# A change to a kernel

A Trainium2 kernel in raw Bass. Each change is traced through the code before it is run; then its result is given, and at the end why.

## The inputs

From the reference program:

~~~python
kernel_name = 'mk_gnn_resnorm_d4_gnn_r8_68a773'
~~~

The reference program's inputs, by name, type and shape:

~~~text
x: float32 [6250, 128]
src: int32 [106250]
dst: int32 [106250]
edge_type_8: int32 [106250]
edge_weight: float32 [106250]
L0_gnn_coef1: float32 [8, 4]
L0_gnn_bases1: float32 [4, 128, 128]
L0_gnn_loopw1: float32 [128, 128]
L0_gnn_bias1: float32 [128]
L0_gnn_coef2: float32 [8, 4]
L0_gnn_bases2: float32 [4, 128, 128]
L0_gnn_loopw2: float32 [128, 128]
L0_gnn_bias2: float32 [128]
L0_gnn_coef3: float32 [8, 4]
L0_gnn_bases3: float32 [4, 128, 128]
L0_gnn_loopw3: float32 [128, 128]
L0_gnn_bias3: float32 [128]
L1_gnn_W: float32 [128, 256]
L1_gnn_b: float32 [128]
L2_gnn_w1: float32 [8, 128, 128]
L2_gnn_sl1: float32 [128, 128]
L2_gnn_b1: float32 [128]
L2_gnn_w2: float32 [8, 128, 128]
L2_gnn_sl2: float32 [128, 128]
L2_gnn_b2: float32 [128]
L3_gnn_W: float32 [128, 256]
L3_gnn_b: float32 [128]
~~~

## The kernel

This version passes the check below. Parts that the changes do not touch are left out, as marked.

~~~python
import concourse.bass as bass
from concourse import mybir
from contextlib import ExitStack
F32 = mybir.dt.float32
BF16 = mybir.dt.bfloat16
I32 = mybir.dt.int32
ALU = mybir.AluOpType
ACT = mybir.ActivationFunctionType
AX = mybir.AxisListType
DVE = mybir.EngineType.DVE
SP = mybir.EngineType.SP
D = 128
# ... lines 13 to 16 left out
WIN = 16
KEYS = WIN * N_RELS
HALF = 8
RING = 2 * HALF
BLOCKS = 8
BLOCK = 104
TILES = BLOCKS * BLOCK
TURNS = TILES // RING
# ... lines 25 to 29 left out
NP = CHUNKS * CHUNK
# ... lines 31 to 33 left out
PARTS = 3
# ... lines 35 to 37 left out
BUCKET = 64
BUCKETS = NP // BUCKET
# ... lines 40 to 48 left out
BLOCK_EDGES = HALF * D
BLOCKS_OF = NP // D
PAD_BUCKET = -(-N_NODES // BUCKET)
NATURAL = KEYS + WIN
THRESHOLDS = NATURAL + D
# ... lines 54 to 74 left out
def edge_passes(eng, P, more, before, turn, opened=None, moved=None):
# ... lines 76 to 133 left out
def build(nc, x, x_cols, src, src_cols, dst, etype, weight_cols, coefs, bases, loops, rel_ws, mean_ws, biases, mean_biases, out):
    with ExitStack() as ctx:
# ... lines 136 to 139 left out
        def sem(name):
            return ctx.enter_context(nc.semaphore(name))
# ... lines 142 to 159 left out
        posT = sb("posT", [D, TILES])
# ... lines 161 to 176 left out
        ones = sb("ones", [128, 128])
# ... lines 178 to 182 left out
        zero = sb("zero", [128, 2 * BLOCKS_OF])
# ... lines 184 to 202 left out
        work = sb("work", [D, 2 * N_RELS * HALF * WIN])
# ... lines 204 to 206 left out
        block_hot = work[:, 0:2 * HALF * 2 * BLOCKS_OF].rearrange("p (h s w b) -> p h s w b", h=2, s=HALF, w=2)
        dst_f, type_f = (hT[0:BLOCK, n * BLOCKS * D:(n + 1) * BLOCKS * D].rearrange("p (c e) -> p c e", e=D) for n in range(2))
        off_i, bucket_i = dst_i, type_i
        bucket_of = edges_i[0:BUCKETS, 0:2, 0:BLOCK_EDGES // 2]
        bucket_hot = ring[0:BUCKETS, RING * D:RING * D + BLOCK_EDGES]
        ranked = ring[0:BUCKETS, RING * D + BLOCK_EDGES:RING * D + 2 * BLOCK_EDGES]
        run = sb("run", [D, BLOCK_EDGES])
        before = run[:, 0:HALF * BUCKETS].rearrange("p (s b) -> p s b", b=BUCKETS)
        starts_of = sb("starts_of", [D, RING])
        total = sb("total", [D, BUCKETS])
        below = sb("below", [D, BUCKETS])
# ... lines 218 to 230 left out
        past = work[0:BUCKETS, 0:2 * GROUPS].rearrange("p (n g) -> p n g", n=2)
# ... lines 232 to 249 left out
        std = sb("std", [128, 4, SUB])
        rstd = sb("rstd", [128, 4, SUB])
        SUM = [bank("sum0"), bank("sum1")]
        MSG = [bank("msg0"), bank("msg1")]
        LIN = [bank("lin0"), bank("lin1")]
        IOTA = bank("iota_ps")
        AGG = bank("agg")
# ... lines 257 to 262 stand in the diff
        weights_in, late_weights_in = sem("weights_in"), sem("late_weights_in")
        dve_step = sem("dve_step")
        src_cast, key_set, low_set = sem("src_cast"), sem("key_set"), sem("low_set")
        turned_in = sem("turned_in")
        tables_set = sem("tables_set")
        row_read = sem("row_read")
        passes_set = sem("passes_set")
# ... lines 270 to 273 left out
        evacuated = [sem(f"evacuated{q}") for q in range(4)]
        messaged = [sem(f"messaged{h}") for h in range(2)]
        added = sem("added")
        pass_moved = sem("pass_moved")
        waits_passed = sem("waits_passed")
        window_set = sem("window_set")
        win_in = [sem(f"win_in{q}") for q in range(4)]
# ... lines 281 to 287 stand in the diff
        off_in = [sem(f"off_in{h}") for h in range(2)]
        near_ready = [sem(f"near_ready{h}") for h in range(2)]
        expanded = [sem(f"expanded{q}") for q in range(4)]
        lanes_set = sem("lanes_set")
        hot_ready = [sem(f"hot_ready{h}") for h in range(2)]
        counted = [sem(f"counted{h}") for h in range(2)]
        counts_closed, share_set = sem("counts_closed"), sem("share_set")
# ... lines 295 to 335 left out
        def apart(eng):
            eng.sem_inc(waits_passed, 1)
# ... lines 338 to 348 left out
        def _(sp):
# ... lines 350 to 418 left out
            with sp.Fori(0, P) as p:
# ... lines 420 to 426 left out
                with sp.Fori(0, TURNS) as i:
                    k = sp.snap(count(P, p, 0, i))
                    for h in range(2):
# ... lines 430 to 433 left out
                        for s in range(HALF):
# ... lines 435 to 437 left out
                            sp.dma_start(win_rows[:, HALF * h + s, :],
                                         tables[(l - 1) % 2][bass.ds(starts[s], WIN), :]).then_inc(win_in[q], 16)
# ... lines 440 to 463 left out
        def _(pool):
            nc.gpsimd.memset(ident[:, :], 0.0).then_inc(consts_set, 1)
            nc.gpsimd.memset(ones[:, :], 1.0).then_inc(consts_set, 1)
# ... lines 467 to 489 left out
            nc.gpsimd.memset(zero[:, :], 0.0).then_inc(lanes_set, 1)
# ... lines 491 to 495 left out
            for l, layer in enumerate(LAYERS):
                r, m = REL_BEFORE[l], MEAN_BEFORE[l]
                if layer["kind"] == MEAN:
                    if m == 0:
# ... lines 500 to 503 left out
                        with pool.Fori(0, P) as p:
# ... lines 505 to 518 left out
                            pool.sem_inc(all_scattered, 1)
# ... lines 520 to 554 left out
                with pool.Fori(0, P) as p:
                    pool.sem_inc(pass_opened, 1)
                    k = pool.snap(count(P, p, r, 0))
                    for i in range(TURNS):
                        for h in range(2):
                            pool.wait_ge(summed[2 * h + 1], k + (i + 1))
                            apart(pool)
                            for s in range(HALF * h, HALF * (h + 1)):
                                if s == RING - 1 and i % QUAD == QUAD - 1:
                                    continue
                                nc.gpsimd.indirect_dma_start(
                                    out=rows_in[:, s, :], out_offset=None, in_=rows_of[:, :],
                                    in_offset=bass.IndirectOffsetOnAxis(ap=srcT_i[:, i * RING + s:i * RING + s + 1], axis=0),
                                ).then_inc(gathered[s], 16)
                    with pool.If(p < more):
                        pool.wait_ge(summed[3], count(P, p, r, TURNS) + 1)
                        apart(pool)
                        for h in range(2):
                            pool.inc_swdge_sem(gathered[HALF * h:HALF * (h + 1)], [gathers(s) for s in range(HALF * h, HALF * (h + 1))],
                                               mode="sub")
        @block.scalar
        def _(act):
            act.sem_inc(evacuated[2], 1)
            act.sem_inc(evacuated[3], 1)
            act.sem_inc(own_kept, 2)
            act.sem_inc(pos_kept, 1)
            act.sem_inc(acc_set, 2)
            act.sem_inc(x_kept, 2)
            for j in range(2):
                act.sem_inc(rows_dma[j], 16)
# ... lines 585 to 591 left out
            act.activation(srcT[:, :], srcT_i, ACT.Copy).then_inc(src_cast, 1)
            for n, (tile, banks) in enumerate(((keyT, SUM), (offT, MSG))):
                for b in range(2):
                    act.wait_ge(turned_in, 2 * n + b + 2)
                    act.activation(tile[:, b * 4 * BLOCK:(b + 1) * 4 * BLOCK], banks[b][:, 0:4 * BLOCK],
                                   ACT.Copy).then_inc(tables_set, 1)
            act.wait_ge(turned_in, 6)
            act.activation(coef[:, :, :, :].rearrange("p n r b -> p (n r b)"), AGG[:, 0:3 * N_RELS * N_BASES],
                           ACT.Copy).then_inc(tables_set, 1)
# ... lines 601 to 605 left out
            def keep_x(stage, c, bank):
                act.wait_ge(back_turned, c + (stage * CHUNKS + 5))
                act.activation(xT[:, held(c)], bank[:, 0:blocks_of(c) * D], ACT.Copy).then_inc(x_kept, 1)
# ... lines 609 to 615 left out
            P = act.value_load(passes[0:1, 0:1], min_val=1, max_val=MAX_PASSES)
            more = act.value_load(passes[0:1, 1:2], min_val=0, max_val=MAX_PASSES - 1)
            for l, layer in enumerate(LAYERS):
                rel = layer["kind"] == REL
                r = REL_BEFORE[l]
                if rel:
                    chunk_loop(act, lambda c, j, n: start_acc(layer, c, j))
                    def keep_pos(i):
                        act.wait_ge(pos_summed, i + (r * TURNS + 2))
                        act.activation(posT[:, bass.ds(i * HALF + r * (TURNS * HALF), HALF)], AGG[:, 0:HALF], ACT.Copy)\
                           .then_inc(pos_kept, 1)
                    def evacuate_ranking(i, k):
                        evacuate(i, k)
                        keep_pos(i)
                    def evacuate(i, k):
                        for h in range(2):
                            act.wait_ge(messaged[h], k + 1)
                            for q in (2 * h, 2 * h + 1):
                                act.wait_ge(summed[q], k + 1 + q % 2)
                                act.activation(
                                    sums[:, h, :, 4 * (q % 2):4 * (q % 2) + 4, :].rearrange("p r t v -> p t r v"),
                                    SUM[q % 2][:, :].rearrange("p (t r v) -> p t r v", t=4, v=WIN),
                                    ACT.Copy).then_inc(evacuated[q], 1)
                else:
                    m = MEAN_BEFORE[l]
                    def keep_own(c, n):
                        act.wait_ge(own_turned, n + (c + 1))
                        act.activation(hT[:, cols(c)], SUM[c % 2][:, :], ACT.Copy).then_inc(own_kept, 1)
                    def tags(k, i):
                        for q in range(4):
                            four = bass.ds(i * RING + 4 * q, 4)
                            act.wait_ge(scattered[q], k * 64 + OPENED)
                            act.activation(scat[:, 4 * q:4 * q + 4, D], srcT[:, four], ACT.Copy)
                            act.activation(scat[:, 4 * q:4 * q + 4, D + 1], dstT[:, four], ACT.Copy).then_inc(tagged[q], 1)
                            if q % 2:
                                weigh_blocks(q // 2, k, i)
                    def weigh_blocks(h, k, i):
                        act.wait_ge(blocks_set[h], k + 1)
                        for t in range(HALF):
                            e = i * RING + HALF * h + t
                            last = act.activation(block_hot[:, h, t, 1, :], block_hot[:, h, t, 0, :], ACT.Copy,
                                                  scale=wgtT[:, e:e + 1])
                        last.then_inc(hot_ready[h], 1)
# ... lines 659 to 671 left out
                if not layer["norm"]:
                    def rows_out(c, j, n, end):
                        if is_chunk(c - 1):
# ... lines 675 to 677 left out
                            act.activation(rows[:, 1 - j, 0:held_by, :].rearrange("p k d -> p (k d)"), LIN[1 - j][:, 0:held_by * D],
                                           ACT.Copy).then_inc(rows_ready, 1)
# ... lines 680 to 689 left out
                def norm_step(c, j, n, end):
                    if is_chunk(c - 2):
                        deviate(c - 2, j)
                    if is_chunk(c - 3):
                        store(act, l, c - 3, 1 - j)
                        if not last_layer:
                            keep_x(n_norm, c - 3, AGG)
# ... lines 697 to 703 left out
        def _(pe):
            for q in (1, 3):
                pe.sem_inc(summed[q], 1)
            pe.sem_inc(lent_placed, 1)
            for h in range(2):
                pe.sem_inc(messaged[h], 1)
            for q in range(4):
                pe.sem_inc(expanded[q], 1)
            for h in range(2):
                pe.sem_inc(counted[h], 1)
            pe.sem_inc(pos_summed, 1)
            pe.sem_inc(grouped, DEEP)
            pe.sem_inc(turned, 2)
            pe.sem_inc(back_turned, 4)
            pe.wait_ge(consts_set, 8)
            def turn_table(tile, banks):
                for b in range(2):
                    for c in range(4):
                        last = nc.tensor.transpose(banks[b][:, c * BLOCK:(c + 1) * BLOCK], tile[:, 4 * b + c, :],
                                                   ident[0:BLOCK, 0:BLOCK])
                    last.then_inc(turned_in, 1)
# ... lines 725 to 736 left out
            nc.tensor.matmul(AGG[:, 0:3 * N_RELS * N_BASES], ones[0:1, :], coef_row[:, :],
                             start=True, stop=True).then_inc(turned_in, 1)
            def back(layer, c, j):
# ... lines 740 to 742 left out
                for s in range(blocks_of(c)):
                    last = nc.tensor.transpose(AGG[:, s * D:(s + 1) * D], rows[:, j, s, :], ident[:, :])
                last.then_inc(back_turned, 1)
# ... lines 746 to 753 left out
            nc.tensor.matmul(AGG[0:CHUNKS, 0:BLOCK], begun_last[:, :], ident[0:BLOCK, 0:BLOCK],
                             start=True, stop=True).then_inc(round_ends_in, 1)
            pe.wait_ge(chunk_rounds_found, 1)
            nc.tensor.matmul(AGG[0:1, 0:CHUNKS], chunk_round[:, :], ident[0:CHUNKS, 0:CHUNKS],
# ... lines 758 to 761 left out
            for l, layer in enumerate(LAYERS):
                rel = layer["kind"] == REL
                r = REL_BEFORE[l]
                if rel:
                    if l == 2:
                        pe.wait_ge(totals_set, 1)
                        pe.wait_ge(pos_kept, 2 * TURNS + 1)
                        nc.tensor.matmul(AGG[:, 0:BUCKETS], ones[0:BUCKETS, :], total[0:BUCKETS, :],
# ... lines 770 to 783 left out
                    if layer["lin"] < 3:
                        W = mix_w
                        pe.wait_ge(part, layer["lin"] + 1)
                    else:
                        W = rel_w[:, layer["lin"] - 3, :, :]
                    if l == 2:
                        pe.wait_ge(past_set, 1)
                        nc.tensor.matmul(AGG[:, 0:2 * GROUPS], ones[0:BUCKETS, :], past.rearrange("p n g -> p (n g)"),
                                         start=True, stop=True).then_inc(past_in, 1)
                        pe.wait_ge(chunk_found, 1)
                        nc.tensor.matmul(AGG[0:1, 0:CHUNKS], chunk_col[:, 1:2], ident[0:CHUNKS, 0:CHUNKS],
                                         start=True, stop=True).then_inc(chunk_turned, 1)
                    def opened(p):
# ... lines 797 to 803 stand in the diff
                                                    start=True, stop=True)
                        last.then_inc(pos_summed, 1)
                    def messages_ranking(i, k):
                        messages(i, k)
                        sum_pos(i)
                    def messages(i, k):
                        gathers_there = pe.snap((i * 3 + 2) // QUAD * 16 + (gathers(RING - 1) * r + 16))
                        lent_there = pe.snap((k + 1) // QUAD * 16 + 1)
                        for h in range(2):
                            for q in (2 * h, 2 * h + 1):
                                pe.wait_ge(onehot_ready[q], k + 1)
                                pe.wait_ge(evacuated[(q + 2) % 4], k + 1)
                                for t in range(4):
# ... lines 817 to 821 left out
                                    last = nc.tensor.matmul(SUM[q % 2][:, t * KEYS:(t + 1) * KEYS], rows_in[:, 4 * q + t, :],
                                                            onehot[:, 4 * q + t, :], start=True, stop=True)
                                last.then_inc(summed[q], 1)
                            for q in (2 * h, 2 * h + 1):
                                pe.wait_ge(evacuated[q], k + 1 + h)
                            pe.wait_ge(added, k * RING + HALF * h + HALF)
                            for n in range(N_RELS):
                                last = nc.tensor.matmul(MSG[h][:, 0:HALF * WIN], W[:, n, :],
                                                        sums[:, h, n, :, :].rearrange("p t v -> p (t v)"),
                                                        start=(n == 0), stop=(n == N_RELS - 1))
                            last.then_inc(messaged[h], 1)
                else:
                    pe.wait_ge(x_kept, 2 + CHUNKS * NORM_BEFORE[l])
                    m = MEAN_BEFORE[l]
                    def own_rows(c, n):
# ... lines 837 to 842 left out
                        for s in range(SUB):
                            at = c * CHUNK + s * D
                            last = nc.tensor.matmul(rows_of[:, s * D:(s + 1) * D], xT[:, at:at + D], mean_wT[:, m, 0, :],
                                                    start=False, stop=(s == SUB - 1))
                        last.then_inc(own_turned, 1)
                    def expand(i, k):
                        for h in range(2):
                            for q in (2 * h, 2 * h + 1):
# ... lines 851 to 853 left out
                                for t in range(4):
                                    e = (4 * (q % 2) + t) * D
                                    last = nc.tensor.matmul(MSG[q % 2][:, t * D:(t + 1) * D], nearT[h][:, e:e + D],
                                                            win_rows[:, 4 * q + t, :], start=True, stop=True)
                                last.then_inc(expanded[q], 1)
                        for h in range(2):
                            pe.wait_ge(hot_ready[h], k + 1)
                            for t in range(HALF):
                                last = nc.tensor.matmul(COUNTED[:, 0:2 * BLOCKS_OF], onehot[:, HALF * h + t, :],
                                                        block_hot[:, h, t, :, :].rearrange("p w b -> p (w b)"),
                                                        start=False, stop=False)
                            last.then_inc(counted[h], 1)
                    pe.wait_ge(folded, 3)
                    if m == 0:
                        pe.wait_ge(rows_ready, 4 + CHUNKS * l)
                        nc.tensor.matmul(COUNTED[:, 0:2 * BLOCKS_OF], ident[:, :], zero[:, :], start=True, stop=False)
# ... lines 870 to 875 left out
                        nc.tensor.matmul(COUNTED[:, 0:2 * BLOCKS_OF], ident[:, :], zero[:, :],
# ... lines 877 to 884 left out
                    def add_up(i, n):
                        x0 = pe.snap(sweeps * (m * GROUPS) + n * DEEP)
                        for g in range(DEEP):
# ... lines 888 to 895 left out
                            for t in range(GROUP):
                                row = group_in[:, g, t, 0:D] if m == 0 else gather_in[:, g, t, :]
                                last = nc.tensor.matmul(MSG[b][:, at * D:(at + 1) * D], row, hots[b][:, at, t, :],
                                                        start=(t == 0), stop=(t == GROUP - 1))
                            last.then_inc(grouped, 1)
                def mix_sums(c, j):
# ... lines 902 to 904 left out
                    for s in range(blocks_of(c)):
                        at = c * CHUNK + s * D
                        last = nc.tensor.matmul(LIN[j][:, s * D:(s + 1) * D], acc[:, at:at + D], mean_wT[:, m, 1, :],
                                                start=True, stop=True)
                    last.then_inc(turned, 1)
                def turn(c, j):
                    pe.wait_ge(y_ready, c + (r * CHUNKS + 1))
                    pe.wait_ge(rows_ready, c + (l * CHUNKS + 3))
                    for s in range(blocks_of(c)):
                        last = nc.tensor.transpose(LIN[j][:, s * D:(s + 1) * D], y[:, j, s * D:(s + 1) * D], ident[:, :])
                    last.then_inc(turned, 1)
# ... lines 916 to 925 left out
                if rel:
                    edge_passes(pe, P, more, r, messages, opened)
                    if l == 1:
                        pe.wait_ge(pos_kept, TURNS + 1)
                        pe.wait_ge(lows_set, 1)
                        for b in range(2):
                            if b:
                                pe.wait_ge(lows_read, b)
                            nc.tensor.matmul(AGG[:, 0:4 * BLOCK], ones[0:BLOCK, :], lows[:, b * 4 * BLOCK:(b + 1) * 4 * BLOCK],
# ... lines 935 to 942 left out
        @block.vector
        def _(dve):
            steps_done = [0]
            def link(ins):
                steps_done[0] += 1
                ins.then_inc(dve_step, 1)
# ... lines 949 to 954 stand in the diff
                dve.sem_inc(near_ready[h], 1)
                dve.sem_inc(bucket_used[h], 1)
            dve.sem_inc(group_added, DEEP)
            dve.sem_inc(all_scattered, 1)
            flat = "p c e -> p (c e)"
            dve.wait_ge(dst_in, 16)
            link(nc.vector.tensor_copy(dst_f[:, :, :], dst_i[:, :, :]))
            link(nc.vector.tensor_reduce(low[:, :], dst_f[:, :, :], AX.X, ALU.min))
            link(nc.vector.scalar_tensor_tensor(type_f[:, :, :].rearrange(flat), dst_f[:, :, :].rearrange(flat), FAR,
                                                dst_f[:, :, :].rearrange(flat), ALU.is_lt, ALU.mult))
# ... lines 965 to 969 left out
            for c in range(BLOCKS):
                ins = nc.vector.tensor_scalar(dst_f[:, c, :], dst_f[:, c, :], low[:, c:c + 1], None, ALU.subtract)
            link(ins)
            dve.wait_ge(turned_in, 1)
            link(nc.vector.tensor_reduce(span_row[:, 0:1], LIN[0][0:1, 0:BLOCK], AX.X, ALU.max))
            for n, more in enumerate((WIN, 0)):
                ins = nc.vector.tensor_scalar(span_i[:, n:n + 1], span_row[:, 0:1], float(more), None, ALU.add)
            link(ins)
            for b in range(2):
                ins = nc.vector.tensor_copy(first_window[:, b * 4 * BLOCK:(b + 1) * 4 * BLOCK], MSG[b][0:1, 0:4 * BLOCK])
            ins.then_inc(row_read, 1)
# ... lines 981 to 984 left out
            nc.vector.scalar_tensor_tensor(type_f[:, :, :].rearrange(flat), dst_f[:, :, :].rearrange(flat), float(N_RELS),
                                           type_f[:, :, :].rearrange(flat), ALU.mult, ALU.add).then_inc(key_set, 1)
            dve.wait_ge(consts_set, 11)
            link(nc.vector.tensor_scalar(tile_i[:, :], tile_i[:, :], RING.bit_length() - 1, None, ALU.logical_shift_right))
            link(nc.vector.tensor_scalar(tile_round[:, :], tile_i[:, :], 1.0, None, ALU.add))
# ... lines 990 to 992 left out
            link(nc.vector.tensor_tensor(begun[:, :, :], begun[:, :, :], tile_round[:, :].unsqueeze(1).broadcast_to(each),
                                         ALU.mult))
            nc.vector.tensor_reduce(begun_last[:, :], begun[:, :, :], AX.X, ALU.max).then_inc(round_ends_found, 1)
            dve.wait_ge(round_ends_in, 1)
            nc.vector.tensor_reduce(chunk_round[:, :], AGG[0:CHUNKS, 0:BLOCK], AX.X, ALU.max).then_inc(chunk_rounds_found, 1)
            dve.wait_ge(round_ends_in, 2)
            nc.vector.tensor_copy(round_end[:, 1:CHUNKS + 1], AGG[0:1, 0:CHUNKS]).then_inc(round_ends_set, 1)
# ... lines 1000 to 1004 left out
            P = dve.value_load(passes[0:1, 0:1], min_val=1, max_val=MAX_PASSES)
            more = dve.value_load(passes[0:1, 1:2], min_val=0, max_val=MAX_PASSES - 1)
            for l, layer in enumerate(LAYERS):
                rel = layer["kind"] == REL
                r, m = REL_BEFORE[l], MEAN_BEFORE[l]
                if rel and layer["lin"] < 3:
# ... lines 1011 to 1018 stand in the diff
                        for e in range(N_RELS):
                            by = coef[:, n, e, b:b + 1]
                            if b == 0:
                                ins = nc.vector.tensor_scalar(mix_w[:, e, :], basis[:, n, b, :], by, None, ALU.mult)
                            else:
                                ins = nc.vector.scalar_tensor_tensor(mix_w[:, e, :], basis[:, n, b, :], by, mix_w[:, e, :],
                                                                     ALU.mult, ALU.add)
                        if b < N_BASES - 1:
                            link(ins)
                    ins.then_inc(part, 1)
                if layer["kind"] == MEAN and m == 0:
                    nc.vector.tensor_copy(window[:, :], first_window[:, :]).then_inc(window_set, 1)
                link(nc.vector.tensor_copy(IOTA[:, 0:THRESHOLDS + BUCKETS], iota[:, :]))
                if rel:
                    link(nc.vector.tensor_copy(window[:, :], first_window[:, :]))
                if l == 1:
                    dve.wait_ge(late_weights_in, 48)
                    for n in range(2):
                        ins = nc.vector.tensor_tensor(mean_wT[:, n, 0, :], mean_wT[:, n, 0, :], ident[:, :], ALU.add)
                    ins.then_inc(folded, 1)
                    nc.vector.tensor_copy(ones_bf[:, :], ones[0:PARTS, 0:D]).then_inc(folded, 1)
# ... lines 1040 to 1043 left out
                    link(nc.vector.tensor_scalar(mean_bias[:, :], bias_part_f[:, 0, :], ident[0:PARTS, 0:1], None, ALU.mult))
                    for n in range(1, PARTS):
                        ins = nc.vector.scalar_tensor_tensor(mean_bias[:, :], bias_part_f[:, n, :], ident[0:PARTS, n:n + 1],
                                                             mean_bias[:, :], ALU.mult, ALU.add)
                        link(ins)
                    nc.vector.tensor_copy(bias_parts[:, :], mean_bias[:, :]).then_inc(folded, 1)
                if l == 2:
                    dve.wait_ge(totals_in, 1)
                    link(nc.vector.tensor_copy(below[:, :], AGG[:, 0:BUCKETS]))
                    link(nc.vector.scalar_tensor_tensor(before[:, 0, :], IOTA[:, NATURAL:NATURAL + BUCKETS], lane[:, 0:1],
                                                        below[:, :], ALU.is_le, ALU.mult, accum_out=upto[:, 0:1]))
                    for n in range(2):
                        nc.vector.tensor_scalar(past[:, n, :], edge_of[0:BUCKETS, :], float(n * (GROUP * D - 1)),
                                                upto[0:BUCKETS, 0:1], ALU.add, ALU.is_ge).then_inc(group_step, 1)
                    dve.wait_ge(group_step, 2)
                    dve.sem_inc(past_set, 1)
                    dve.wait_ge(past_in, 1)
                    link(nc.vector.tensor_scalar(group_low[:, :], AGG[:, 0:GROUPS], float(BUCKET), None, ALU.mult))
                    link(nc.vector.tensor_scalar(group_begun, group_low[0:CHUNKS, :], chunk_col[:, 0:1], None, ALU.is_lt))
                    link(nc.vector.tensor_reduce(chunk_col[:, 1:2], group_begun, AX.X, ALU.add))
                    link(nc.vector.scalar_tensor_tensor(group_span[:, :], AGG[0:1, GROUPS:2 * GROUPS], float(BUCKET),
                                                        group_low[0:1, :], ALU.mult, ALU.subtract))
                    dve.sem_inc(chunk_found, 1)
                    link(nc.vector.tensor_reduce(span2[:, 0:1], group_span[:, :], AX.X, ALU.max))
                    for n, more_nodes in enumerate((SPAN, 0)):
                        ins = nc.vector.tensor_scalar(span2_i[:, n:n + 1], span2[:, 0:1], float(more_nodes), None, ALU.add)
                    link(ins)
# ... lines 1071 to 1073 left out
                    link(nc.vector.tensor_scalar(chunk_i[:, :], AGG[0:1, 0:CHUNKS], float(DEEP - 1), None, ALU.add))
                    nc.vector.tensor_scalar(group_end[:, 1:CHUNKS + 1], chunk_i[:, :], DEEP.bit_length() - 1, None,
                                            ALU.logical_shift_right).then_inc(groups_set, 1)
                    dve.wait_ge(pos_kept, 2 * TURNS + 1)
                def onehots(h, i, k):
                    dve.wait_ge(summed[2 * h + 1], k + 1)
                    each = [D, 4, KEYS]
                    for q in (2 * h, 2 * h + 1):
                        nc.vector.tensor_tensor(onehot[:, 4 * q:4 * q + 4, :], IOTA[:, 0:KEYS].unsqueeze(1).broadcast_to(each),
                                                keyT[:, bass.ds(i * RING + 4 * q, 4)].unsqueeze(2).broadcast_to(each),
                                                ALU.is_equal).then_inc(onehot_ready[q], 1)
                def adds(h, i, k):
                    _, starts = nc.values_load_multi_w_load_instructions(
                        window[0:1, bass.ds(i * RING + HALF * h, HALF)], engines=[DVE], min_val=0, max_val=NP - WIN,
                        skip_runtime_bounds_check_because="starts are destinations, held to NP - WIN on the chip")
                    dve.wait_ge(messaged[h], k + 2)
                    for s in range(HALF):
                        dve.wait_ge(added, k * RING + (RING + HALF * h + s))
                        at = bass.ds(starts[s], WIN)
                        nc.vector.tensor_tensor(acc[:, at], MSG[h][:, s * WIN:(s + 1) * WIN], acc[:, at],
                                                ALU.add).then_inc(added, 1)
                def flats():
# ... lines 1096 to 1098 left out
                    nc.vector.tensor_scalar(pad_bucket[:, :], dst_f[:, BLOCKS - 1, :], FAR / 2, float(PAD_BUCKET),
                                            ALU.is_ge, ALU.mult).then_inc(flats_step, 1)
                    dve.wait_ge(src_flat_in, 16)
                    nc.vector.tensor_scalar(bucket_i, bucket_i, BUCKET.bit_length() - 1, None,
                                            ALU.logical_shift_right).then_inc(flats_step, 1)
                    dve.wait_ge(flats_step, 3)
                    nc.vector.scalar_tensor_tensor(offT[:, PADS:TILES], pad[:, :], 0.5, offT[:, PADS:TILES],
                                                   ALU.is_lt, ALU.mult).then_inc(flats_step, 1)
                    nc.vector.scalar_tensor_tensor(srcT[:, PADS:TILES], pad[:, :], float(PAD_BUCKET * BUCKET), srcT[:, PADS:TILES],
# ... lines 1108 to 1114 stand in the diff
                def rank(i):
                    n = dve.snap(i + r * TURNS)
                    half = BLOCK_EDGES // 2
                    for h in range(2):
                        dve.wait_ge(bucket_in[h], n * 16 + 16)
# ... lines 1120 to 1138 stand in the diff
                        if t >= HALF:
                            dve.wait_ge(settle_step, done + (t - HALF + 1))
                        nc.vector.scalar_tensor_tensor(before[:, t % HALF, :], IOTA[:, THRESHOLDS:THRESHOLDS + BUCKETS],
                                                       srcT[:, bass.ds(i * RING + t, 1)], below[:, :], ALU.is_le, ALU.mult,
                                                       accum_out=starts_of[:, t:t + 1]).then_inc(settle_step, 1)
                    dve.wait_ge(settle_step, done + RING)
                    at = bass.ds(i * RING, RING)
                    nc.vector.scalar_tensor_tensor(posT[:, at], starts_of[:, :], -1.0, posT[:, at],
                                                   ALU.add, ALU.add).then_inc(settle_step, 1)
                    dve.wait_ge(settle_step, done + (RING + 1))
                def destinations():
                    for c in range(BLOCKS):
                        ins = nc.vector.tensor_scalar(lows[:, c * BLOCK:(c + 1) * BLOCK], ident[0:BLOCK, 0:BLOCK],
                                                      low[:, c:c + 1], None, ALU.mult)
                    ins.then_inc(lows_set, 1)
                    for b in range(2):
                        part_of = slice(b * 4 * BLOCK, (b + 1) * 4 * BLOCK)
                        dve.wait_ge(lows_in, b + 1)
                        nc.vector.tensor_tensor(dstT[:, part_of], offT[:, part_of], AGG[:, 0:4 * BLOCK], ALU.add).then_inc(lows_read, 1)
                    dve.wait_ge(lows_read, 2)
                    link(nc.vector.tensor_scalar(dstT, dstT, float(N_NODES - 1), None, ALU.min))
                def locate(i, k):
                    at = bass.ds(i * RING, RING)
# ... lines 1162 to 1168 left out
                    nc.vector.scalar_tensor_tensor(inside[:, :], offT[:, at], low_lane[:, 0:1], since[:, :], ALU.is_ge, ALU.mult)\
                      .then_inc(place_step, 1)
                    dve.wait_ge(place_step, done + 3)
                    nc.vector.tensor_scalar(block_of[:, :], block_i[:, :], gone[:, 0:1], None, ALU.add).then_inc(place_step, 1)
                    nc.vector.tensor_tensor(away[:, :], posT[:, at], aside[:, :], ALU.subtract).then_inc(place_step, 1)
                    dve.wait_ge(place_step, done + 5)
                    nc.vector.scalar_tensor_tensor(lane_of[:, :], block_of[:, :], -float(D), srcT[:, at], ALU.mult, ALU.add)\
                      .then_inc(place_step, 1)
                    dve.wait_ge(place_step, done + 6)
                    nc.vector.tensor_tensor(away[:, :], away[:, :], inside[:, :], ALU.mult).then_inc(place_step, 1)
                    dve.wait_ge(place_step, done + 8)
                    nc.vector.tensor_tensor(pos_i[:, at], away[:, :], aside[:, :], ALU.add).then_inc(place_set, 1)
                    nc.vector.tensor_scalar(aside[:, :], aside[:, :], float(RING * D), None, ALU.add).then_inc(place_step, 1)
                    dve.wait_ge(place_step, done + 9)
                def nears(h, k):
                    dve.wait_ge(off_in[h], k * 16 + 16)
                    dve.wait_ge(expanded[2 * h + 1], k + 1)
                    nc.vector.tensor_tensor(nearT[h], near_off[:, h, :], near_lane[0:WIN, 0:1].broadcast_to([WIN, HALF * D]),
                                            ALU.is_equal).then_inc(near_ready[h], 1)
                def source_hots(h, i, k):
                    dve.wait_ge(counted[h], k + 1)
                    each = [D, GROUP, D]
                    for q in (2 * h, 2 * h + 1):
                        nc.vector.tensor_tensor(onehot[:, 4 * q:4 * q + 4, :],
                                                IOTA[:, NATURAL:NATURAL + D].unsqueeze(1).broadcast_to(each),
                                                lane_of[:, 4 * q:4 * q + 4].unsqueeze(2).broadcast_to(each), ALU.is_equal)
                    each = [D, HALF, BLOCKS_OF]
                    nc.vector.tensor_tensor(block_hot[:, h, :, 0, :],
                                            IOTA[:, NATURAL:NATURAL + BLOCKS_OF].unsqueeze(1).broadcast_to(each),
                                            block_of[:, HALF * h:HALF * (h + 1)].unsqueeze(2).broadcast_to(each), ALU.is_equal).then_inc(blocks_set[h], 1)
                def scales(h, i, k):
                    for q in (2 * h, 2 * h + 1):
                        dve.wait_ge(expanded[q], k + 2)
                        dve.wait_ge(scattered[q], k * 64 + OPENED)
                        nc.vector.tensor_tensor(scat[:, 4 * q:4 * q + 4, 0:D], MSG[q % 2][:, :].rearrange("p (t d) -> p t d", d=D),
                                                wgtT[:, bass.ds(i * RING + 4 * q, 4)].unsqueeze(2).broadcast_to([D, 4, D]),
                                                ALU.mult).then_inc(scaled[q], 1)
# ... lines 1206 to 1214 left out
                def group_adds(b, i, n):
# ... lines 1216 to 1220 left out
                    for g in range(GROUP):
                        dve.wait_ge(group_added, x0 + (DEEP + GROUP * b + g))
                        at = bass.ds(starts[g], SPAN)
                        nc.vector.tensor_tensor(acc[:, at], MSG[b][:, g * SPAN:(g + 1) * SPAN], acc[:, at],
                                                ALU.add).then_inc(group_added, 1)
# ... lines 1226 to 1234 left out
                def sweep_end(p, m):
                    nc.vector.tensor_scalar(groups_at[:, :], groups_at[:, :], float(SPAN), float(NP - SPAN),
                                            ALU.add, ALU.min).then_inc(sweep_moved, 1)
                    nc.vector.tensor_scalar(IOTA[:, NATURAL:NATURAL + D], IOTA[:, NATURAL:NATURAL + D], float(SPAN), None,
                                            ALU.add).then_inc(sweep_moved, 1)
                    dve.wait_ge(sweep_moved, left * (2 * m) + p * 2 + 2)
                    apart(dve)
                if rel:
# ... lines 1243 to 1252 left out
                    def moved(p):
                        nc.vector.tensor_scalar(window[:, :], window[:, :], float(WIN), float(NP - WIN),
                                                ALU.add, ALU.min).then_inc(pass_moved, 1)
# ... lines 1256 to 1259 left out
                else:
                    m = MEAN_BEFORE[l]
                    if m == 0:
# ... lines 1263 to 1270 left out
                        with dve.Fori(0, P) as p:
# ... lines 1272 to 1298 left out
                            nc.vector.tensor_scalar(window[:, :], window[:, :], float(WIN), float(NP - WIN),
                                                    ALU.add, ALU.min).then_inc(window_set, 1)
# ... lines 1301 to 1309 left out
                def combine(c, j):
# ... lines 1311 to 1315 left out
                    for s in range(blocks_of(c)):
                        b = c * SUB + s
                        ins = nc.vector.scalar_tensor_tensor(y[:, j, s * D:(s + 1) * D], LIN[j][:, s * D:(s + 1) * D],
                                                             share[:, 1 if layer["weighted"] else 0, b:b + 1],
                                                             hT[:, b * D:(b + 1) * D], ALU.mult, ALU.add)
                    ins.then_inc(combined, 1)
                    dve.wait_ge(combined, m * CHUNKS + c + 1)
                    for s in range(blocks_of(c)):
                        ins = nc.vector.bn_stats(stats[:, j, s, :], y[:, j, s * D:(s + 1) * D])
                    ins.then_inc(stats_done, 1)
                def columns(c, j, end):
# ... lines 1327 to 1332 left out
                    if not layer["add"]:
                        ins = nc.vector.tensor_scalar(new, acc[:, at], 0.0, None, ALU.max)
                    else:
                        ins = nc.vector.scalar_tensor_tensor(new, acc[:, at], 0.0, nodes[layer["add"][0]][:, at], ALU.max, ALU.add)
                        if len(layer["add"]) == 2:
                            ins.then_inc(part, 1)
                            dve.wait_ge(part, c + 4)
                            ins = nc.vector.tensor_tensor(new, new, nodes[layer["add"][1]][:, at], ALU.add)
                    ins.then_inc(y_ready, 1)
# ... lines 1342 to 1345 left out
                def moments(c, j):
                    dve.wait_ge(turned, c + (l * CHUNKS + 3))
                    for s in range(blocks_of(c)):
                        ins = nc.vector.bn_stats(stats[:, j, s, :], LIN[j][:, s * D:(s + 1) * D])
                    ins.then_inc(stats_done, 1)
                def variances(c, j):
                    dve.wait_ge(stats_done, c + (n_norm * CHUNKS + 1))
                    apart(dve)
                    for s in range(blocks_of(c)):
                        ins = nc.vector.bn_aggr(mv[:, j, s, :], stats[:, j, s, :])
                    ins.then_inc(var_ready, 1)
                def normalise(c, j, n):
# ... lines 1358 to 1362 left out
                    for s in range(blocks_of(c)):
                        new = (LIN[j] if rel else y[:, j, :])[:, s * D:(s + 1) * D]
                        ins = nc.vector.tensor_scalar(rows[:, j, s, :], new, mv[:, j, s, 0:1],
                                                      rstd[:, j, s:s + 1], ALU.subtract, ALU.mult)
                    ins.then_inc(rows_ready, 1)
# ... lines 1368 to 1379 left out
                def mean_step(c, j, end):
                    if is_chunk(c):
                        dve.wait_ge(group_added, sweeps * (m * GROUPS) + left * GROUPS + end * DEEP + DEEP)
                        dve.sem_inc(agg_ready, 1)
# ... lines 1384 to 1458 left out
~~~

## The check

Each version is built for the chip and then run in the instruction-level simulator with its race detector on. The run must end, and the outputs must be finite and agree with the reference within bounds. A version can fail by a data race, a semaphore race, a deadlock, NaN or inf, wrong values, a read of memory that it has not written, or a refusal by the build. The simulator fills memory that was never written with NaN and refuses most reads of bytes that still belong to an earlier tile. The race detector takes semaphore waits and drains, with what follows from them, as order. Queue order serves between TensorE's matmuls and transposes, except in the row-tile case below; on another engine it does not order a compute instruction's write after an earlier compute instruction's read, whatever the distance. It also counts as data races, when nothing orders them, two engines on one PSUM bank and 32-partition quadrant, reads included; two matmuls from different row tiles of one tiling mode into one bank and quadrant; and two Pool instructions in which different Q7 cores both read or both write the same 16 partitions, the cores being counted from each operand's start partition. A wait on an engine's compute instruction covers its earlier compute instructions. Most reads of SBUF or PSUM bytes last written under another tensor's name are refused, padding included.

## Change 1, to the kernel above

~~~diff
--- before.py
+++ after.py
@@ -257,6 +257,7 @@
         near_lane = IOTA[:, THRESHOLDS + BUCKETS:THRESHOLDS + BUCKETS + 1]
         inside, since, aside = (
             IOTA[:, THRESHOLDS + BUCKETS + 1 + n * RING:THRESHOLDS + BUCKETS + 1 + (n + 1) * RING] for n in range(3))
+        so_far = AGG[0:BUCKETS, 0:BLOCK_EDGES // 2]
         COUNTED = LIN[0]
         consts_set = sem("consts_set")
         src_in, dst_in, type_in, wgt_in = sem("src_in"), sem("dst_in"), sem("type_in"), sem("wgt_in")
@@ -281,7 +282,7 @@
         src_flat_in, flats_set, flats_out = sem("src_flat_in"), sem("flats_set"), sem("flats_out")
         bucket_in = [sem(f"bucket_in{h}") for h in range(2)]
         bucket_used = [sem(f"bucket_used{h}") for h in range(2)]
-        rank_step, ranked_set, pos_summed, pos_kept = sem("rank_step"), sem("ranked_set"), sem("pos_summed"), sem("pos_kept")
+        rank_step, rank_used, pos_summed, pos_kept = sem("rank_step"), sem("rank_used"), sem("pos_summed"), sem("pos_kept")
         totals_set, totals_in = sem("totals_set"), sem("totals_in")
         lows_set, lows_in, lows_read, pass_step = sem("lows_set"), sem("lows_in"), sem("lows_read"), sem("pass_step")
         place_set, place_step = sem("place_set"), sem("place_step")
@@ -797,7 +798,7 @@
                         pe.wait_ge(pass_opened, P * r + p + 1)
                         apart(pe)
                     def sum_pos(i):
-                        pe.wait_ge(ranked_set, i + (r * TURNS + 1))
+                        pe.wait_ge(rank_used, i * 2 + (2 * r * TURNS + 3))
                         pe.wait_ge(pos_kept, i + (r * TURNS + 1))
                         for t in range(HALF):
                             last = nc.tensor.matmul(AGG[:, t:t + 1], ranked[:, t * D:(t + 1) * D], ones[0:BUCKETS, 0:1],
@@ -949,6 +950,7 @@
                 dve.wait_ge(dve_step, steps_done[0])
             dve.sem_inc(added, RING)
             dve.sem_inc(rows_ready, 4)
+            dve.sem_inc(rank_used, 1)
             for q in (2, 3):
                 dve.sem_inc(scaled[q], 1)
             for h in range(2):
@@ -1011,8 +1013,9 @@
                     n = layer["lin"]
                     if l == 2:
                         dve.wait_ge(rank_step, 4 * TURNS + 1)
+                        dve.wait_ge(pos_kept, 2 * TURNS + 1)
                         nc.vector.tensor_scalar(total[0:BUCKETS, :], ident[0:BUCKETS, 0:BUCKETS],
-                                                run[0:BUCKETS, BLOCK_EDGES - 1:BLOCK_EDGES], None, ALU.mult).then_inc(totals_set, 1)
+                                                so_far[:, BLOCK_EDGES // 2 - 1:BLOCK_EDGES // 2], None, ALU.mult).then_inc(totals_set, 1)
                     dve.wait_ge(tables_set, 5)
                     dve.wait_ge(weights_in, 16 * 4)
                     for b in range(N_BASES):
@@ -1108,7 +1111,7 @@
                                                    ALU.mult, ALU.add).then_inc(flats_step, 1)
                     nc.vector.tensor_tensor(bucket_i[:, BLOCKS - 1, :], bucket_i[:, BLOCKS - 1, :], pad_bucket[:, :],
                                             ALU.add).then_inc(flats_set, 1)
-                    nc.vector.memset(run[:, :], 0.0).then_inc(rank_step, 1)
+                    nc.vector.tensor_copy(so_far[:, BLOCK_EDGES // 2 - 1:BLOCK_EDGES // 2], zero[0:BUCKETS, 0:1]).then_inc(rank_step, 1)
                     nc.vector.tensor_scalar(chunk_col[:, 0:1], lane[0:CHUNKS, :], 1.0, float(CHUNK),
                                             ALU.add, ALU.mult).then_inc(flats_step, 1)
                     dve.wait_ge(flats_step, 6)
@@ -1120,19 +1123,18 @@
                         nc.vector.tensor_scalar(bucket_hot[:, h * half:(h + 1) * half], bucket_of[:, h, :], lane[0:BUCKETS, 0:1],
                                                 None, ALU.is_equal).then_inc(bucket_used[h], 1)
                     for h in range(2):
+                        part_of = slice(h * half, (h + 1) * half)
                         dve.wait_ge(bucket_used[h], n + 2)
                         dve.wait_ge(rank_step, n * 2 + (h + 1))
-                        hot = bucket_hot[:, h * half:(h + 1) * half]
-                        last = BLOCK_EDGES - 1 if h == 0 else half - 1
-                        nc.vector.tensor_tensor_scan(run[0:BUCKETS, h * half:(h + 1) * half], hot,
+                        dve.wait_ge(rank_used, n * 2 + (h + 1))
+                        if h == 0:
+                            dve.wait_ge(pos_kept, n + 1)
+                        nc.vector.tensor_tensor_scan(so_far, bucket_hot[:, part_of],
                                                      IOTA[0:BUCKETS, KEYS:KEYS + 1].broadcast_to([BUCKETS, half]),
-                                                     run[0:BUCKETS, last:last + 1], ALU.add, ALU.max).then_inc(rank_step, 1)
-                    dve.wait_ge(pos_summed, n + 1)
-                    for h in range(2):
-                        part_of = slice(h * half, (h + 1) * half)
+                                                     so_far[:, half - 1:half], ALU.add, ALU.max).then_inc(rank_step, 1)
                         dve.wait_ge(rank_step, n * 2 + (h + 2))
-                        ins = nc.vector.tensor_tensor(ranked[:, part_of], run[0:BUCKETS, part_of], bucket_hot[:, part_of], ALU.mult)
-                    ins.then_inc(ranked_set, 1)
+                        nc.vector.tensor_tensor(ranked[:, part_of], so_far, bucket_hot[:, part_of], ALU.mult)\
+                           .then_inc(rank_used, 1)
                 def settle(i):
                     done = dve.snap(i * (RING + 1))
                     for t in range(RING):
~~~

### Trace

1. The hunks, in order.
   - Hunk 1 adds `so_far = AGG[0:BUCKETS, 0:BLOCK_EDGES // 2]`. BLOCK_EDGES is 8·128 = 1024, so this is columns 0..511 of PSUM bank AGG, the whole 2 KiB.
   - Hunk 2 replaces semaphore `ranked_set` by `rank_used`.
   - Hunk 3 makes `sum_pos` on TensorE wait on `rank_used`.
   - Hunk 4 gives `rank_used` a first increment from VectorE.
   - Hunk 5 reads `total`'s scalar from AGG column 511 and adds a `pos_kept` wait.
   - Hunk 6 replaces the memset of `run` by a one-column copy of `zero` into AGG column 511.
   - Hunk 7 scans into `so_far`, half by half, multiplying each half into `ranked` before the next scan. It drops the `pos_summed` wait and adds `rank_used` and `pos_kept` waits.

2. Operand legality.
   - The scan has `bucket_hot` in SBUF, a broadcast column of IOTA in PSUM, and the initial `so_far[:, half - 1:half]` as a [P,1] scalar in PSUM. The Trainium skill (PSUM page) allows VectorE one PSUM tensor input and does not count pointer scalars, so one is used.
   - The product takes `so_far` from PSUM and `bucket_hot` from SBUF, again one.
   - `total` takes `ident` from SBUF and a PSUM scalar.
   - The writes into AGG are by VectorE into a bank that holds fp32 matmul results, 512 words, within one bank. All operands start at partition 0.

3. Does the scan's output overwrite its own initial value too early? Column 511 is both the initial operand and the last output element. The initial value is needed by the first element, and column 511 is written after the 511 others. The carry is per partition, so the last output is the running count at the end of the half. That is the value the old code took from column 511 or 1023.

4. Counts of `rank_step`.
   - Hunk 6's copy gives 1, and each turn gives 2.
   - Turn 0, h=0 waits 1; its product waits 2. For h=1 the scan waits 2 and its product 3.
   - Turn n=5: 11, 12, then 12, 13.
   - Last turn n=2·TURNS−1: the final value is 4·TURNS+1, which matches `dve.wait_ge(rank_step, 4 * TURNS + 1)`.

5. Counts of `rank_used`.
   - The first increment gives 1, and each product gives 1.
   - Turn 0: scan h=0 waits 1 (met), product raises it to 2, scan h=1 waits 2, product raises it to 3.
   - Turn 5: the waits are 11 and 12, and the end is 13.
   - The scan therefore never writes `so_far` before the previous product has read it. All increments come from VectorE in order, so no wait can be met by a different increment than the intended one.
   - `sum_pos` waits 2i + 2r·TURNS + 3: 3 at n=0, 13 at n=5, and 4·TURNS+1 at the last. Each is the value after the turn's second product. The r=1 start waits 2·TURNS+3, after turn TURNS.

6. AGG now has three users per turn: VectorE scan and product, TensorE `sum_pos`, ScalarE `keep_pos`. Can two meet in a bank and quadrant?
   - VectorE to TensorE: `sum_pos` waits `rank_used` for both products.
   - TensorE to ScalarE: `keep_pos` waits `pos_summed` n+2, with the first increment being 1, so the turn's own matmul is meant.
   - ScalarE to VectorE: `if h == 0: dve.wait_ge(pos_kept, n + 1)`. The first `act.sem_inc(pos_kept, 1)` serves n=0; at n=5 it needs 6, that is, keeps of turns 0..4. The h=1 scan follows in the same queue and TensorE cannot enter before the second product.
   - The cycle closes for the first, middle and last turns.

7. The removed `dve.wait_ge(pos_summed, n + 1)` protected `ranked` from being rewritten while TensorE read it for the previous turn. `pos_kept` n+1 follows the activation that waited `pos_summed` n+1, so the order is carried through ScalarE.
   - `bucket_hot` rewritten by the next turn: its readers are the scans and the products. TensorE's `messages_ranking` places `sum_pos(i)` before the next `messages`, and its wait now covers both products just as `ranked_set` did. A VectorE wait on `added` in `adds`, standing between the two turns' `rank`, covers these scans and products. The exact place of `rank` in the turn is left out, and the change does not move it.

8. Does the stronger wait deadlock? VectorE in turn n waits for ScalarE's `keep_pos(n-1)`. ScalarE reaches it after `evacuate(n-1)`, whose inputs are complete once TensorE has got through `messages(n-1)`. TensorE reaches `sum_pos(n-1)` only after those messages, and the old code already waited for that matmul. ScalarE's step then needs nothing from VectorE's turn n. No cycle.

9. Does column 511 survive between scans?
   - `sum_pos` writes `AGG[:, t:t + 1]` for t=0..7. Those are separate start matmuls; the Trainium skill (PSUM page) says `first_mm` clears bits over the bank, not data, and unwritten bytes stay readable by VectorE. VectorE's writes do not depend on the bits. Column 511 keeps its value.
   - `lows` at l=1 writes `AGG[:, 0:4 * BLOCK]`, columns 0..415, below 511. It waits `pos_kept` TURNS+1, after the first ranking's last access, and VectorE waits `lows_read` 2 in `destinations`.
   - `back` writes `AGG[:, s * D:(s + 1) * D]`, up to column 511 for four blocks. That would destroy the carry if layer 0 or layer 1 were normalised. The layer table is left out. The two-term add waits `part` at c+4, which is three mixes plus c+1, so that layer comes no earlier than l=2. This fits norm after the rankings but does not prove it.

10. Hunk 6's copy. Earlier AGG users on other engines are the coefficient matmul, ScalarE's copy of it, and the round-end matmuls. VectorE has waited `tables_set` 5 (4 + 1, the coefficient copy last) in the l=0 mix, and `round_ends_in` 2 before that. `flats` is defined after the mix in the layer body, so its write is later. The lines after the round-end matmuls are left out.
   - `zero` is written by `nc.gpsimd.memset(zero[:, :], 0.0).then_inc(lanes_set, 1)`. Is it ordered before VectorE's read? The first lines of `flats` and the place of the `lanes_set` wait are left out. `flats` also reads `lane`, so some wait on Pool's setup must stand before it; whether it reaches `zero` cannot be read.

11. Hunk 5. `total` reads column 511 after `rank_step` 4·TURNS+1 and `pos_kept` 2·TURNS+1, so TensorE and ScalarE have left the bank. TensorE writes `AGG[:, 0:BUCKETS]` only after `totals_set`. That closes the read before the write.

12. `run` without its memset: `before` is a view of `run`, and its printed uses only write it with accumulating outputs elsewhere (`upto`, `starts_of`). No unwritten read of `run` is left.

13. Weighing. No fault is shown by the printed lines. The riskiest access is the scan that rewrites AGG in each turn, closed by `dve.wait_ge(pos_kept, n + 1)` together with the `rank_used` wait in `sum_pos`. The unseen risks are the carry in column 511 against `back`, which would give wrong values, and the order of `zero`, which would give a race. The forecast is a pass.

Verdict before the run: it passes the check (chance of passing: 72 in 100).

### Result

The version passed the check. It also gave the right result on a Trainium2 chip.

## Why change 1 passed

A near version failed with a data race:

~~~text
PsumBankConflict: PSUM bank conflict (core 0): DVE READ(iota_ps) and the earlier PE WRITE(iota_ps) both use PSUM bank 6, partitions 0-31, and nothing orders them: the earlier instruction is PE instruction #81 and engine DVE is only synchronized with PE instructions through #57.
Prior Instruction I-34743 :  PE Matmult out=[dt.float32@iota_ps_set+432:[[512, 128], [1, 1]]] in=[dt.float32@ones_set:[[128, 104], [1, 1]], dt.float32@ring_set+3968:[[4160, 104], [1, 128]]] start_tensor_calc=True stop_tensor_calc=True tile_size=(128, 128) tile_position=(0, 0)  update:S[pos_summed]++1
[cut]
~~~

From that version to this one (the hunks that bear on the fault; one other is left out):

~~~diff
--- before.py
+++ after.py
@@ -258,5 +258,4 @@
         inside, since, aside = (
             IOTA[:, THRESHOLDS + BUCKETS + 1 + n * RING:THRESHOLDS + BUCKETS + 1 + (n + 1) * RING] for n in range(3))
-        pos_of = IOTA[:, THRESHOLDS + BUCKETS + 1 + 3 * RING:THRESHOLDS + BUCKETS + 1 + 3 * RING + HALF]
         so_far = AGG[0:BUCKETS, 0:BLOCK_EDGES // 2]
         COUNTED = LIN[0]
@@ -625,5 +624,5 @@
                     def keep_pos(i):
                         act.wait_ge(pos_summed, i + (r * TURNS + 2))
-                        act.activation(posT[:, bass.ds(i * HALF + r * (TURNS * HALF), HALF)], pos_of, ACT.Copy)\
+                        act.activation(posT[:, bass.ds(i * HALF + r * (TURNS * HALF), HALF)], AGG[:, 0:HALF], ACT.Copy)\
                            .then_inc(pos_kept, 1)
                     def evacuate_ranking(i, k):
@@ -803,5 +802,5 @@
                         pe.wait_ge(pos_kept, i + (r * TURNS + 1))
                         for t in range(HALF):
-                            last = nc.tensor.matmul(pos_of[:, t:t + 1], ranked[:, t * D:(t + 1) * D], ones[0:BUCKETS, 0:1],
+                            last = nc.tensor.matmul(AGG[:, t:t + 1], ranked[:, t * D:(t + 1) * D], ones[0:BUCKETS, 0:1],
                                                     start=True, stop=True)
                         last.then_inc(pos_summed, 1)
@@ -1128,9 +1128,9 @@
                         dve.wait_ge(rank_step, n * 2 + (h + 1))
                         dve.wait_ge(rank_used, n * 2 + (h + 1))
+                        if h == 0:
+                            dve.wait_ge(pos_kept, n + 1)
                         nc.vector.tensor_tensor_scan(so_far, bucket_hot[:, part_of],
                                                      IOTA[0:BUCKETS, KEYS:KEYS + 1].broadcast_to([BUCKETS, half]),
                                                      so_far[:, half - 1:half], ALU.add, ALU.max).then_inc(rank_step, 1)
-                        if h == 0:
-                            dve.wait_ge(pos_summed, n + 1)
                         dve.wait_ge(rank_step, n * 2 + (h + 2))
                         nc.vector.tensor_tensor(ranked[:, part_of], so_far, bucket_hot[:, part_of], ALU.mult)\
~~~

It could most easily have broken in bank AGG, which now holds both the scan output `so_far` and the position sums, and so is used by three engines in every ranking turn. The order goes round in a ring. `pe.wait_ge(rank_used, i * 2 + (2 * r * TURNS + 3))` holds TensorE until both products have read `so_far`. `keep_pos` waits on `pos_summed`. `dve.wait_ge(pos_kept, n + 1)`, placed before the h = 0 scan, keeps VectorE out of the bank until the previous turn's copy is done.

The near version put the sums in `pos_of`, a slice of IOTA, which VectorE reads as a constant table. The message names the TensorE write (the matmul that increments `pos_summed`, in `iota_ps`) but not the exact VectorE instruction. Likely it is the scan's operand `IOTA[0:BUCKETS, KEYS:KEYS + 1]` or the table read in `onehots`. There, `dve.wait_ge(pos_summed, n + 1)` came only after the h = 0 scan.

In this version the matmul writes `AGG[:, t:t + 1]`, so TensorE no longer writes IOTA in these turns, and the scan waits first. The deciding rule is in the check and the Trainium skill's PSUM page: two engines on one bank and quadrant must be ordered, even at different columns.

The trace in hindsight. The forecast was right. Step 6 decided it: the ring from products to matmuls to ScalarE's copy to the next scan, with n = 0 needing `pos_kept` 1 and n = 5 needing 6; the recount agrees. Steps 4, 5 and 7 supply its counts and carry the removed `pos_summed` wait through ScalarE. 

Steps 9 and 10 rested on left-out lines: where `back` first runs against the carry in column 511, and which wait covers `zero`. The pass settles both for the simulator, and the chip's right result shows no harm in that run.

To carry over. When scratch data moves into a PSUM bank, list every engine that touches any column of that bank and check that waits order each turn's hand-over all the way round, including the last reader before the next turn's first write. A free column of a table bank is not private when another engine reads that bank.
